# A change to a kernel

A Trainium2 kernel in raw Bass. Each change is traced through the code before it is run; then its result is given, and at the end why.

## The inputs

From the reference program:

~~~python
kernel_name = 'mk_decoder_preln_d1_seqx_r8_77fd4f'
~~~

The reference program's inputs, by name, type and shape:

~~~text
x: float32 [8, 128, 128]
ctx_1024: float32 [8, 128, 128]
mask_Bx1xSxS2_bk1: bool [8, 1, 128, 128]
L0_attn_Wq_w: float32 [128, 128]
L0_attn_Wq_b: float32 [128]
L0_attn_Wk_w: float32 [128, 128]
L0_attn_Wk_b: float32 [128]
L0_attn_Wv_w: float32 [128, 128]
L0_attn_Wv_b: float32 [128]
L0_attn_convq_w: float32 [128, 128, 3]
L0_attn_convq_b: float32 [128]
L0_attn_convk_w: float32 [128, 128, 3]
L0_attn_convk_b: float32 [128]
L0_attn_qproj_w: float32 [128, 256]
L0_attn_qproj_b: float32 [128]
L0_attn_kproj_w: float32 [128, 256]
L0_attn_kproj_b: float32 [128]
L0_attn_tau1_w: float32 [256, 1, 3]
L0_attn_tau1_b: float32 [256]
L0_attn_tau2_w: float32 [16, 256, 1]
L0_attn_tau2_b: float32 [16]
L0_attn_del1_w: float32 [256, 1, 3]
L0_attn_del1_b: float32 [256]
L0_attn_del2_w: float32 [16, 256, 1]
L0_attn_del2_b: float32 [16]
L0_attn_out_w: float32 [128, 128]
L0_attn_out_b: float32 [128]
L0_xattn_Wq: float32 [128, 128]
L0_xattn_bq: float32 [128]
L0_xattn_Wk: float32 [128, 128]
L0_xattn_bk: float32 [128]
L0_xattn_Wv: float32 [128, 128]
L0_xattn_bv: float32 [128]
L0_xattn_Wo: float32 [128, 128]
L0_xattn_bo: float32 [128]
L0_ffn_router_w: float32 [64, 128]
L0_ffn_e_bias: float32 [64]
L0_ffn_Wg: float32 [64, 128, 64]
L0_ffn_Wu: float32 [64, 128, 64]
L0_ffn_Wd: float32 [64, 64, 128]
L0_ffn_SWg: float32 [128, 128]
L0_ffn_SWu: float32 [128, 128]
L0_ffn_SWd: float32 [128, 128]
~~~

## The kernel

This version passes the check below. Parts that the changes do not touch are left out, as marked.

~~~python
from contextlib import ExitStack
import concourse.bass as bass
from concourse import mybir
F32 = mybir.dt.float32
F32R = mybir.dt.float32r
F16 = mybir.dt.float16
BF16 = mybir.dt.bfloat16
I32 = mybir.dt.int32
U8 = mybir.dt.uint8
ALU = mybir.AluOpType
ACT = mybir.ActivationFunctionType
AX = mybir.AxisListType
P = 128
B = 8
T = B * P
H, DK = 16, 8
G = 4
J = H // G
HALF = T // 2
E, I = 64, 64
PAIRS = E * I // P
GE = 8
TOP_GROUPS, TOP_K = 4, 8
ROUTE_SCALE = 2.5
# ... lines 25 to 36 stand in the diff
PACK_A = dict(ident=P, woT=P, ones_rows=1, wqT=P, wkT=P, wvT=P, cq=3 * P, ck=3 * P, qp1T=P, qp2T=P, kp1T=P, kp2T=P,
              tau1=6, tau1b=2, del1=6, del1b=2, tau2T=32, del2T=32,
              bq=1, bk=1, cqb=1, ckb=1, qpb=1, kpb=1, tau2b=1, bv=P, bo=P, del2b=H)
PACK_B = dict(wq=P, wk=P, wv=P, wo=P, bq=1, bk=1, bv=P, bo=P, routerT=E, e_bias=E)
# ... lines 41 to 46 left out
def decoder_layer(nc, x, ctxT, mask, pack_a, pack_b, w3, outT):
    cols_a, n_a = columns(PACK_A)
    cols_b, n_b = columns(PACK_B)
    with ExitStack() as ctx:
        def sb(name, shape, dt=F32):
            return ctx.enter_context(nc.sbuf_tensor(name, shape, dt))
        def sem(name):
            return ctx.enter_context(nc.semaphore(name))
        bank = [ctx.enter_context(nc.psum_tensor(f"bank{i}", [P, 512], F32)) for i in range(8)]
        kept = cols_a["ones_rows"][1]
        pa = sb("pa", [P, max(n_a, kept + E * I // 2)])
# ... lines 58 to 61 left out
        ring = sb("ring", [P, RING, 3, P])
        xres = sb("xres", [P, B, P])
# ... lines 64 to 72 stand in the diff
        identr = sb("identr", [P, P], F32R)
        warm = sb("warm", [P, 1])
# ... lines 75 to 81 stand in the diff
        probs = conv[:, :, :, :].rearrange("p a b t -> p (a b t)").rearrange("p (i j t) -> p i j t", i=8, j=J)
        tau2r = sb("tau2r", [P, 2, H, DK])
# ... lines 84 to 88 left out
        khl = [sb(f"khl{n}", [P, 2, B, P], F32R) for n in range(2)]
        pick = sb("pick", [P, 4, G, P], F32R)
        qst = sb("qst", [P, G, B, P], F32R)
        kst = [sb(f"kst{n}", [P, G, B, P], F32R) for n in range(2)]
        kbd = sb("kbd", [P, 2, G, J, P], F32R)
        qbd = sb("qbd", [P, 2, G, J, P], F32R)
# ... lines 95 to 101 stand in the diff
        xhl = khl[1][:, :, :, :].rearrange("p a b t -> p a (b t)")
        flat_tau, flat_q = (t[:, :, :].rearrange("p b t -> p (b t)") for t in (tauT, qc))
        flat_k = kin[:, :, :].rearrange("p b t -> p (b t)")
        HB, HE = B // 2, B // 2 * E
        sc = flat_tau[:, 0:2 * HE].rearrange("p (b e) -> p b e", b=B)
        masked, replaced = (flat_tau[:, HE * i:HE * i + HE].rearrange("p (b e) -> p b e", b=HB) for i in (2, 3))
        gcmp = flat_q[:, 0:3 * HE].rearrange("p (i b g f) -> p i b g f", i=3, b=HB, g=GE)
        coef = flat_q[:, 3 * HE:4 * HE].rearrange("p (b e) -> p b e", b=HB)
# ... lines 110 to 126 stand in the diff
        ld_x, ld_a, ld_b, ld_ctx, ld_mask = (sem(f"ld_{n}") for n in ("x", "a", "b", "ctx", "mask"))
        ld_w = [sem(f"ld_w{i}") for i in range(RING)]
        dve_step = sem("dve_step")
# ... lines 130 to 132 left out
        xn_ready = sem("xn_ready")
# ... lines 134 to 175 left out
        scores_ready = sem("scores_ready")
        coef_ready = sem("coef_ready")
        coefT_done = sem("coefT_done")
        coefT_ready = sem("coefT_ready")
        xhi_ready = sem("xhi_ready")
        xlo_ready = sem("xlo_ready")
        x3T_ready = sem("x3T_ready")
        whigu_ready = sem("whigu_ready")
        wlogu_ready = sem("wlogu_ready")
        whid_ready = sem("whid_ready")
        wlod_ready = sem("wlod_ready")
        rows_ready = sem("rows_ready")
        ones_ready = sem("ones_ready")
        sel_ready = sem("sel_ready")
        bank4_zeroed = sem("bank4_zeroed")
        values_scaled = sem("values_scaled")
        coefb_done = sem("coefb_done")
        gate_done = sem("gate_done")
        up_done = sem("up_done")
        silu_done = sem("silu_done")
        gu_done = sem("gu_done")
        h_done = sem("h_done")
        hhi_ready = sem("hhi_ready")
        hlo_ready = sem("hlo_ready")
        down_done = sem("down_done")
# ... lines 201 to 205 left out
            def link(ins):
                ins.then_inc(step, 1)
                count[0] += 1
                eng.wait_ge(step, count[0])
            return link, count
        def normalise(eng, link, n, lo, hi, fused):
            v, y, a, vh = (nwt[:, i, lo:hi] for i in range(4))
            eng.wait_ge(stats_ready, B * n + hi)
            link(eng.tensor_scalar(v, mv[:, lo:hi, 1], EPS, None, ALU.add))
            link(eng.tensor_scalar(vh, v, -0.5, None, ALU.mult))
            link(eng.tensor_scalar(y.bitcast(I32), v.bitcast(I32), -0.5, RSQRT_MAGIC, ALU.mult, ALU.add))
            for _ in range(3):
                link(eng.tensor_tensor(a, vh, y, ALU.mult))
                link(eng.tensor_tensor(a, a, y, ALU.mult))
                if fused:
                    link(eng.scalar_tensor_tensor(out=y, in0=a, scalar=1.5, in1=y, op0=ALU.add, op1=ALU.mult))
                else:
                    link(eng.tensor_scalar(a, a, 1.5, None, ALU.add))
                    link(eng.tensor_tensor(y, y, a, ALU.mult))
            if n > 0:
                eng.wait_ge(xT_done, 2 * n - 1 + lo // 4)
            for b in range(lo, hi):
                eng.tensor_scalar(xn[:, b, :], xres[:, b, :], mv[:, b, 0:1], nwt[:, 1, b:b + 1],
                                  ALU.subtract, ALU.mult).then_inc(xn_ready, 1)
        def add_bias(eng, bias, lo, hi, done):
            eng.wait_ge(xn_ready, done)
            eng.tensor_tensor(xres[:, lo:hi, :], xres[:, lo:hi, :],
                              bias.unsqueeze(1).broadcast_to([P, hi - lo, P]), ALU.add).then_inc(bias_added, 1)
        def wait(eng, signal, value):
            if not isinstance(value, int) or value > 0:
                eng.wait_ge(signal, value)
# ... lines 237 to 252 stand in the diff
            sp.dma_start(pa[:, 0:n_a], pack_a).then_inc(ld_a, 16)
            sp.dma_start(ctxs[:, :, :], ctxT.rearrange("p (b t) -> p b t", b=B)).then_inc(ld_ctx, 16)
            sp.dma_start(pb[:, :], pack_b).then_inc(ld_b, 16)
            sp.dma_start(masku[:, :, :], mask.rearrange("b q k -> q b k")).then_inc(ld_mask, 16)
            w3v = w3.rearrange("p (n m c) -> p n m c", m=3, c=P)
            for pair in range(RING):
                sp.dma_start(ring[:, pair, :, :], w3v[:, pair, :, :]).then_inc(ld_w[pair], 16)
            sp.wait_ge(rows_ready, 3)
            for s in range(1, STEPS):
                n, b = s // B, s % B
                sp.wait_ge(kst_ready, G * (2 * n + b // 4 + 1))
                wait(sp, scored, G * (s - 1))
# ... lines 265 to 280 stand in the diff
            sp.wait_ge(stored, 32)
        @block.tensor
        def _(pe):
# ... lines 284 to 287 left out
            def turn_inputs(n, c, out):
                for b in range(4 * c, 4 * c + 4):
                    pe.wait_ge(xn_ready, B * n + b + 1)
                    last = pe.transpose(out[:, P * (b % 4):P * (b % 4) + P], xn[:, b, :], ident)
                last.then_inc(xT_done, 1)
# ... lines 293 to 313 left out
            for c in range(2):
                for k in range(3):
                    last = mm(bank[5 + c][:, :], foldq[:, k, :], half(qin, c, k), k == 0, k == 2)
# ... lines 317 to 319 left out
            for c in range(2):
                for r in range(2):
                    last = mm(bank[3 + c][:, :], tau2r[:, r, :, :], conv[:, r, 4 * c:4 * c + 4, :], r == 0, r == 1)
                last.then_inc(tau_done, 1)
            pe.wait_ge(in_copied, 4)
            for c in range(2):
                for k in range(3):
                    last = mm(bank[7 - 7 * c][:, :], foldk[:, k, :], half(kin, c, k), k == 0, k == 2)
# ... lines 328 to 330 left out
            def values(n, c, out):
                for b in range(4 * c, 4 * c + 4):
                    last = mm(out[:, P * (b % 4):P * (b % 4) + P], xnT[:, b, 1:1 + P] if n == 0 else ctxs[:, b, :],
# ... lines 334 to 348 left out
            for b in range(B):
                for r in range(2):
                    last = mm(bank[3][:, H * b:H * b + H], conv[:, 2 + r, b, :], pa[:, d0 + H * r:d0 + H * r + H],
# ... lines 352 to 426 left out
            def turn_on(s):
                pe.wait_ge(normed, s + 1)
                pe.transpose(bank[6][:, 0:P], on[:, :, :].rearrange("p h d -> p (h d)"), ident)\
                    .then_inc(on_turned, 1)
            def project(s):
                pe.wait_ge(on_copied, s + 1)
                mm(bank[6][:, P:2 * P], onT[:, :], A("woT") if s < B else Bw("wo")).then_inc(projected, 1)
# ... lines 434 to 448 left out
            def router_scores(c, out):
                pe.wait_ge(x3T_ready, c + 1)
                for b in range(4 * c, 4 * c + 4):
                    last = mm(out[:, E * (b % 4):E * (b % 4) + E], xnT[:, b, 1:1 + P], pb[:, r0:r1])
                last.then_inc(logits_done, 1)
# ... lines 454 to 463 left out
            for s in range(STEPS + 1):
# ... lines 465 to 531 left out
                    second_inputs(inputs)
                if s == STEPS - 2:
# ... lines 534 to 608 stand in the diff
            def half(t, c, shift=0):
                return t[:, 4 * c:4 * c + 4, shift:shift + P]
            def four(b):
                return bank[b][:, :].rearrange("p (b t) -> p b t", b=4)
            def copy_inputs(n, c, b):
                act.wait_ge(xT_done, 2 * n + c + 1)
                act.activation(half(xnT, c, 1), four(b), ACT.Copy).then_inc(xT_copied, 1)
# ... lines 616 to 619 left out
            def first_taps(n, w, bias):
                for r in range(2):
                    w0, b0 = cols_a[w][0] + 3 * r, cols_a[bias][0] + r
                    act.activation(conv[:, 2 * n + r, :, :], xnT[:, :, 0:P], ACT.Identity,
                                   bias=pa[:, b0:b0 + 1], scale=pa[:, w0:w0 + 1]).then_inc(conv_part, 1)
            def gelu(n):
                for r in range(2):
                    act.wait_ge(conv_done, 2 * n + r + 1)
                    act.activation(conv[:, 2 * n + r, :, :], conv[:, 2 * n + r, :, :], ACT.Gelu).then_inc(gelu_done, 1)
            def biased(dst, n, bias, banks):
                for c in range(2):
                    act.wait_ge(in_done, 2 * n + c + 1)
                    act.activation(half(dst, c, 1), four(banks[c]), ACT.Identity, bias=A(bias)).then_inc(in_copied, 1)
# ... lines 633 to 666 left out
            for j in range(2):
                r = slice(32 * j, 32 * j + 32)
                last = act.activation(kbd[r, 0, :, j, :], kst[0][r, :, 0, :].bitcast(F32), ACT.Copy)
# ... lines 670 to 680 left out
            def copy_on(s):
                act.wait_ge(on_turned, s + 1)
                wait(act, projected, s)
                act.activation(onT[:, :], bank[6][:, 0:P], ACT.Copy).then_inc(on_copied, 1)
            def exponential(s, g):
                i = G * s + g
                act.wait_ge(scoredT, i + 1)
                wait(act, pv_done, i - 7)
                act.activation(probs[:, i % 8, :, :].rearrange("p j t -> p (j t)"), bank[2 + i % 2][:, :],
                               ACT.Exp, scale=SCALE).then_inc(exped, 1)
            def queries_with_max(s):
                act.wait_ge(max_turned, s + 1)
                wait(act, scoredT, G * (s - 1))
                for j in range(2):
                    r = slice(32 * j, 32 * j + 32)
                    last = act.activation(qbd[r, s % 2, :, j, :], bank[5][r, :].rearrange("p (g t) -> p g t", g=G),
                                          ACT.Copy)
                last.then_inc(qbd_high, 1)
            def expert_inputs(c, b):
                act.wait_ge(xT_done, 4 + c + 1)
                act.activation(half(xnT, c, 1), four(b), ACT.Copy).then_inc(x3T_ready, 1)
                act.activation(xhl[:, 0, HALF * c:HALF * c + HALF].rearrange("p (b t) -> p b t", b=4),
# ... lines 703 to 713 stand in the diff
            def later_stacked(what, n, c, g):
                if what == "q":
                    act.wait_ge(q_stacked, G * c + g + 1)
                    act.activation(half(qst[:, g, :, :], c), four(7), ACT.Copy).then_inc(qst_ready, 1)
                elif what == "k":
                    stacked_keys(n, c, g)
            for s in range(STEPS + 1):
                inputs, making = {6: 0, 10: 1}.get(s), {7: 0, 11: 1}.get(s)
                more = [lambda e=e: later_stacked(*e) for e in AT_STEP.get(s, [])]
                if s < STEPS:
# ... lines 724 to 726 left out
                if making is not None:
                    act.wait_ge(q_done, 3 + making)
                    act.activation(half(qhl[:, 0, :, :], making), four(7), ACT.Identity, bias=Bw("bq"))\
# ... lines 730 to 741 left out
                if s < STEPS:
# ... lines 743 to 745 left out
                if s < STEPS:
# ... lines 747 to 751 left out
                if s == STEPS - 2:
                    expert_inputs(0, 7)
# ... lines 754 to 792 stand in the diff
            link, steps = chain(dve, dve_step)
            def stats_of(b):
# ... lines 795 to 798 left out
            def four(b):
                return bank[b][:, :].rearrange("p (b t) -> p b t", b=4)
            dve.wait_ge(ld_x, 16)
            for b in range(B):
                dve.bn_stats(stats[:, b, :], xres[:, b, :]).then_inc(dve_step, 1)
            steps[0] += B
            dve.wait_ge(dve_step, steps[0])
            for b in range(B):
                dve.bn_aggr(mv[:, b, :], stats[:, b, :]).then_inc(stats_ready, 1)
            normalise(dve, link, 0, 0, B, True)
            dve.wait_ge(ld_a, 16)
            t0 = cols_a["tau2T"][0]
            dve.tensor_copy(tau2r[:, :, :, :].rearrange("p r h d -> p (r h) d"),
                            pa[:, t0:t0 + 2 * H].unsqueeze(2).broadcast_to([P, 2 * H, DK])).then_inc(const_ready, 1)
# ... lines 813 to 830 left out
            for m, at in ((0, S_HI), (0, S_LO), (1, S_MID), (2, S_HI), (2, S_MID), (3, S_LO)):
                rows = pick[:, m, :, :].rearrange("p g r -> p (g r)").rearrange("p (h r) -> p h r", h=H)
                dve.wait_ge(rows_ready, 3)
                last = dve.tensor_copy(rows[:, :, at:at + DK], ident.rearrange("p (h d) -> p h d", h=H))
# ... lines 835 to 839 left out
            def values(n, c, bias, b0):
                dve.wait_ge(v_done, 2 * n + c + 1)
                for b in range(4 * c, 4 * c + 4):
                    last = dve.tensor_tensor(
# ... lines 844 to 872 left out
            for j in range(2, J):
                r = slice(32 * j, 32 * j + 32)
                last = dve.tensor_copy(kbd[r, 0, :, j, :], kst[0][r, :, 0, :].bitcast(F32))
# ... lines 876 to 882 left out
            def split_max(s):
                dve.wait_ge(maxed, G * s + G)
                wait(dve, max_turned, s)
                cols = negmax[:, :, :].rearrange("p g (j c) -> p g j c", j=J)
                link(dve.tensor_copy(cols[:, :, :, 0:1].bitcast(F32R), rawmax[:, s % 2, :, :].unsqueeze(3)))
                dve.tensor_tensor(cols[:, :, :, 1:2], rawmax[:, s % 2, :, :].unsqueeze(3), cols[:, :, :, 0:1],
                                  ALU.subtract).then_inc(max_split, 1)
            def queries_with_max(s):
                dve.wait_ge(max_turned, s + 1)
                wait(dve, scoredT, G * (s - 1))
                for j in range(2, J):
                    r = slice(32 * j, 32 * j + 32)
                    last = dve.tensor_copy(qbd[r, s % 2, :, j, :], bank[5][r, :].rearrange("p (g t) -> p g t", g=G))
                last.then_inc(qbd_ready, 1)
            def norm(s):
                dve.wait_ge(o_turned, s + 1)
                o = bank[6][:, :].rearrange("p (h c) -> p h c", h=H)
                link(dve.reciprocal(rec[:, :].unsqueeze(2), o[:, :, DK:DK + 1]))
                wait(dve, on_turned, s)
                dve.tensor_tensor(on[:, :, :], o[:, :, 0:DK], rec[:, :].unsqueeze(2).broadcast_to([P, H, DK]),
                                  ALU.mult).then_inc(normed, 1)
            def add_residual(s):
                b = s % B
                dve.wait_ge(projected, s + 1)
                dve.wait_ge(bias_added, 1 if s < B else 2 + b // 4)
# ... lines 908 to 930 stand in the diff
                taken[0] += n
                return flat_k[:, taken[0] - n:taken[0]]
            pairs = lambda w: scratch(NG * w).rearrange("p (n e) -> p n e", e=w)
# ... lines 934 to 978 stand in the diff
                dve.wait_ge(dve_step, steps[0])
                for b in range(HB):
# ... lines 981 to 996 stand in the diff
                dve.wait_ge(q_stacked, G * (2 + c) + g + 1)
                dve.tensor_copy(half(qst[:, g, :, :], c), four(5)).then_inc(qst_odd, 1)
# ... lines 999 to 1001 left out
            dve.tensor_tensor(edelta[:, :, :], bank[3][:, 0:B * H].rearrange("p (b h) -> p b h", b=B),
                              A("del2b").unsqueeze(1).broadcast_to([P, B, H]), ALU.add).then_inc(delta_sum, 1)
# ... lines 1004 to 1011 left out
            for s in range(STEPS + 1):
                ahead = s + 1 < STEPS
# ... lines 1014 to 1024 left out
                if ahead and not early:
                    c = 0 if s == 7 else 1
                    dve.wait_ge(qhi_ready, 3 + c)
                    dve.scalar_tensor_tensor(out=half(qhl[:, 1, :, :], c), in0=four(7), scalar=Bw("bq"),
                                             in1=half(qhl[:, 0, :, :], c).bitcast(F32), op0=ALU.add,
                                             op1=ALU.subtract).then_inc(qlo_ready, 1)
# ... lines 1031 to 1035 left out
                elif ahead:
                    second_stacked(c, 1)
                    maximum(s + 1, 0)
# ... lines 1039 to 1045 stand in the diff
                    maximum(s + 1, 2)
# ... lines 1047 to 1079 stand in the diff
                pool.memset(t[:, :, 0:1], 0.0).then_inc(pads_ready, 1)
                pool.memset(t[:, :, P + 1:P + 2], 0.0).then_inc(pads_ready, 1)
            pool.memset(kbd[:, :, :, :, :].bitcast(F32), 0.0).then_inc(rows_ready, 1)
            pool.memset(pick[:, :, :, :].bitcast(F32), 0.0).then_inc(rows_ready, 1)
            for v in vs:
# ... lines 1085 to 1089 left out
            for g in range(1, GE):
# ... lines 1091 to 1094 left out
            pool.tensor_scalar(maskb[:, :, :], masku[:, :, :], MASKED, None, ALU.mult).then_inc(mask_ready, 1)
            link, steps = chain(pool, pool_step)
            pool.wait_ge(delta_ready, 2)
            pool.wait_ge(v_copied, 2)
            v0 = vs[0][:, :, :, :].rearrange("p b h d -> p (b h) d")
            pool.tensor_tensor(v0, v0, edelta[:, :, :].rearrange("p b h -> p (b h)").unsqueeze(2)
                               .broadcast_to([P, B * H, DK + 1]), ALU.mult).then_inc(values_scaled, 1)
# ... lines 1102 to 1104 left out
            link(pool.tensor_tensor(i2[:, :], ident[:, 0:E], ident[:, E:2 * E], ALU.add))
            pool.tensor_copy(sel[:, :, :], i2[:, :].unsqueeze(2).broadcast_to([P, E, I])).then_inc(sel_ready, 1)
            pool.wait_ge(ld_b, 16)
# ... lines 1108 to 1126 stand in the diff
    import concourse.bacc as bacc
    from concourse.bass_utils import run_bass_kernel_spmd
# ... lines 1129 to 1133 left out
    row = lambda v: np.broadcast_to(v.reshape(1, -1), (P, v.size))
    taps = lambda w: w.transpose(0, 2, 1).reshape(P, 3 * P)
    second = lambda w: w.reshape(H, P, 2).transpose(1, 2, 0).reshape(P, 2 * H)
    part_a = dict(
        ident=np.eye(P, dtype=np.float32),
        ones_rows=col(np.float32(np.arange(P) % 32 < 2)), wqT=att("Wq_w").T, wkT=att("Wk_w").T, wvT=att("Wv_w").T,
        cq=taps(att("convq_w")), ck=taps(att("convk_w")),
        qp1T=att("qproj_w")[:, :P].T, qp2T=att("qproj_w")[:, P:].T,
        kp1T=att("kproj_w")[:, :P].T, kp2T=att("kproj_w")[:, P:].T,
# ... lines 1143 to 1169 left out
~~~

## The check

Each version is built for the chip and then run in the instruction-level simulator with its race detector on. The run must end, and the outputs must be finite and agree with the reference within bounds. A version can fail by a data race, a semaphore race, a deadlock, NaN or inf, wrong values, a read of memory that it has not written, or a refusal by the build. The simulator fills memory that was never written with NaN and refuses most reads of bytes that still belong to an earlier tile.

## Change 1, to the kernel above

~~~diff
--- before.py
+++ after.py
@@ -25,12 +25,12 @@
 EPS = 1e-5
 STEPS = 2 * B
 S_HI, S_MID, S_LO = 2, 2 + DK, 2 + 2 * DK
-UNITS = 2 * (PAIRS + 1)
+PER_HALF = PAIRS + 1
+UNITS = 2 * PER_HALF
 LAG = 3
-RING = 4
-PEELED = 4
+RING = 8
 BODY = 8
-TRIPS = 7
+LOOPS = ((8, 3), (40, 3))
 SCALE = DK ** -0.5
 MASKED = -1e15 / SCALE
 RSQRT_MAGIC = 1597463007.0
@@ -64,9 +64,8 @@
         xnT = sb("xnT", [P, B, P + 2])
         qin = sb("qin", [P, B, P + 2])
         kin = sb("kin", [P, B, P + 2])
-        two = sb("two", [P, 2, B, P])
-        ctxs = two[:, 0, :, :]
-        xn = two[:, 1, :, :]
+        ctxs = sb("ctxs", [P, B, P])
+        xn = sb("xn", [P, B, P])
         masku = sb("masku", [P, B, P], U8)
         maskb = sb("maskb", [P, B, P], BF16)
         identb = sb("identb", [P, P], BF16)
@@ -75,7 +74,8 @@
         stats = sb("stats", [P, B, 6])
         mv = sb("mv", [P, B, 2])
         nwt = sb("nwt", [P, 4, B])
-        foldq = sb("foldq", [P, 3, P])
+        oT = sb("oT", [P, G, P])
+        foldq = oT[:, 0:3, :]
         foldk = sb("foldk", [P, 3, P])
         foldb = sb("foldb", [P, 2])
         conv = sb("conv", [P, 4, B, P])
@@ -95,7 +95,6 @@
         vs = [sb(f"vs{n}", [P, B, H, DK + 1]) for n in range(2)]
         rawmax = sb("rawmax", [P, 2, G, J])
         negmax = sb("negmax", [P, G, P])
-        oT = sb("oT", [P, G, P])
         on = sb("on", [P, H, DK])
         rec = sb("rec", [P, H])
         onT = sb("onT", [P, P])
@@ -110,17 +109,19 @@
         sfc = flat_k[:, 0:HE].rearrange("p (b g e) -> p b g e", b=HB, g=GE)
         low = sb("low", [P, GE, GE])
         top8 = sb("top8", [P, B, 8])
-        chl = sb("chl", [P, B, 2, E], F16)
+        halves = conv[:, :, :, :].rearrange("p a b t -> p (a b t)").bitcast(F16)
+        chl = halves[:, 2 * T:3 * T].rearrange("p (b a e) -> p b a e", b=B, a=2)
         identh = sb("identh", [P, P], F16)
-        cT = sb("cT", [P, T], F16)
+        cT = halves[:, 3 * T:4 * T]
         sel = pa[:, kept:kept + E * I // 2].bitcast(F16).rearrange("p (e i) -> p e i", e=E)
         i2 = sb("i2", [P, E])
-        parts = khl[0][:, :, :, :].rearrange("p a b t -> p (a b) t")
-        whigu, wlogu = (parts[:, 4 * i:4 * i + 4, :].rearrange("p (k m) c -> p k m c", k=2) for i in range(2))
-        whid, wlod = (parts[:, 8 + 2 * i:10 + 2 * i, :] for i in range(2))
+        parts = kst[0][:, :, :, :].rearrange("p g b t -> p (g b) t")
+        whigu, wlogu = (parts[:, 8 * i:8 * i + 8, :].rearrange("p (k m) c -> p k m c", k=4) for i in range(2))
+        whid, wlod = (parts[:, 16 + 4 * i:20 + 4 * i, :] for i in range(2))
         sg = qin[:, :, 0:P]
         gu = conv[:, 0, :, :]
-        hx = two[:, :, :, :].rearrange("p i (c b) t -> p (i c) b t", c=2)
+        hx = [vs[i // 2][:, :, :, :].rearrange("p b h d -> p (b h d)")[:, HALF * (i % 2):HALF * (i % 2) + HALF]
+              .rearrange("p (b t) -> p b t", b=4) for i in range(4)]
         outs = qc[:, :, :].rearrange("p (c b) t -> p c (b t)", c=2)
         hhi = qbd[:, 0, :, :, :].rearrange("p g j t -> p g (j t)")
         hlo = qbd[:, 1, :, :, :].rearrange("p g j t -> p g (j t)")
@@ -237,16 +238,20 @@
         LATER = [(what, 0, 1, g) for g in range(G) for what in "qk"] + [("k", 1, c, g) for c in range(2) for g in range(G)]
         LATER[8:8], LATER[11:11] = [("v", 1, 0, 0)], [("v", 1, 1, 0)]
         AT_STEP = {0: LATER[0:4], 1: LATER[4:8], 2: LATER[8:11], 3: LATER[11:14], 4: LATER[14:16], 5: LATER[16:18]}
-        def loaded(pair, k):
-            return 16 * (pair // RING) + 16 if isinstance(pair, int) else 4 * (pair - k) + 16 * (k // RING) + 16
-        def over_units(eng, body, last):
-            for n in range(PEELED):
-                body(0, n)
-            with eng.Fori(0, TRIPS) as it:
-                for k in range(PEELED, PEELED + BODY):
-                    body(it, k)
-            for n in range(PEELED + BODY * TRIPS, last):
-                body(0, n)
+        def loaded(it, k):
+            return 16 * it + (16 * (k // RING) + 16)
+        def over_units(eng, body, last, first=0):
+            n = first
+            for start, trips in LOOPS:
+                if n <= start:
+                    for k in range(n, start):
+                        body(0, k)
+                    with eng.Fori(0, trips) as it:
+                        for k in range(start, start + BODY):
+                            body(it, k)
+                    n = start + BODY * trips
+            for k in range(n, last):
+                body(0, k)
         @block.sync
         def _(sp):
             sp.dma_start(xres[:, :, :], x.rearrange("(b p) d -> p b d", p=P)).then_inc(ld_x, 16)
@@ -265,16 +270,14 @@
                 for j in range(J):
                     sp.dma_start(kbd[32 * j:32 * j + 32, s % 2, :, j, :].bitcast(F32),
                                  kst[n][32 * j:32 * j + 32, :, b, :].bitcast(F32)).then_inc(kbd_ready[s % 2], 16)
-            def load(pair, slot):
-                sp.wait_ge(wlogu_ready, pair + (1 - RING))
-                sp.wait_ge(wlod_ready, pair + (1 - RING))
-                src = w3v[:, pair, :, :] if isinstance(pair, int) else w3v[:, bass.ds(pair, 1), :, :]\
+            def load(it, k):
+                n, pair = BODY * it + k, BODY * it + k % PER_HALF
+                sp.wait_ge(wlogu_ready, n + (1 - RING))
+                sp.wait_ge(wlod_ready, n + (1 - RING))
+                src = w3v[:, pair, :, :] if isinstance(it, int) else w3v[:, bass.ds(pair, 1), :, :]\
                     .rearrange("p o m c -> p (o m) c")
-                sp.dma_start(ring[:, slot, :, :], src).then_inc(ld_w[slot], 16)
-            with sp.Fori(0, (PAIRS - RING) // RING) as it:
-                for k in range(RING):
-                    load(RING * it + (RING + k), k)
-            load(PAIRS, PAIRS % RING)
+                sp.dma_start(ring[:, k % RING, :, :], src).then_inc(ld_w[k % RING], 16)
+            over_units(sp, load, UNITS, RING)
             for c in range(2):
                 sp.wait_ge(out_copied, c + 1)
                 sp.dma_start(outT[:, HALF * c:HALF * c + HALF], outs[:, c, :]).then_inc(stored, 16)
@@ -534,75 +537,81 @@
                     turn_inputs(2, 0, bank[7])
                 if s == STEPS - 1:
                     router_scores(0, bank[7])
-                if s >= 1:
+                if 1 <= s < STEPS:
                     turn_on(s - 1)
             def accumulate_residual(b):
                 pe.wait_ge(residual, B + b + 1)
                 pe.matmul(bank[b // 4][:, P * (b % 4):P * (b % 4) + P], xres[:, b, :], ident,
                           start=(b % 4 == 0), stop=False, skip_group_check=True)
-            def products(pair, n, k):
-                c, w = k % 2, k // 2 % 2
+            def products(it, k):
+                n, c, w, p = BODY * it + k, k // PER_HALF, k % 4, k % 2
                 xh, xl = xhl[:, 0, HALF * c:HALF * c + HALF], xhl[:, 1, HALF * c:HALF * c + HALF]
-                if c == 0:
-                    pe.wait_ge(wlogu_ready, pair + 1)
+                pe.wait_ge(wlogu_ready, n + 1)
                 for m, (out, signal, used) in enumerate((
-                        (bank[2 + c], gate_done, silu_done), (bank[4 + c], up_done, gu_done))):
+                        (bank[2 + p], gate_done, silu_done), (bank[4 + p], up_done, gu_done))):
                     wait(pe, used, n + (-1))
                     mm(out[:, :], whigu[:, w, m, :], xh, True, False)
                     mm(out[:, :], whigu[:, w, m, :], xl, False, False)
                     mm(out[:, :], wlogu[:, w, m, :], xh, False, True).then_inc(signal, 1)
-            project(STEPS - 1)
+            def turn_coefficients(c):
+                pe.wait_ge(coef_ready, c + 1)
+                for b in range(4):
+                    last = pe.transpose(bank[1][:, :].bitcast(F16)[:, P * b:P * b + P],
+                                        chl[:, 4 * c + b, :, :].rearrange("p a e -> p (a e)"), identh[:, :])
+                last.then_inc(coefT_done, 1)
             pe.wait_ge(xhi_ready, 1)
             pe.wait_ge(xlo_ready, 1)
             pe.wait_ge(exped, G * STEPS)
             pe.wait_ge(o_copied, STEPS)
-            products(0, 0, 0)
+            products(0, 0)
+            turn_on(STEPS - 1)
+            products(0, 1)
+            project(STEPS - 1)
             pe.wait_ge(maxed, G * STEPS)
-            for b in range(B):
+            for b in range(4):
                 accumulate_residual(b)
-            turn_inputs(2, 1, bank[3])
-            router_scores(1, bank[7])
-            pe.wait_ge(xhi_ready, 2)
-            pe.wait_ge(xlo_ready, 2)
-            def turn_coefficients(c):
-                pe.wait_ge(coef_ready, c + 1)
-                for b in range(4 * c, 4 * c + 4):
-                    last = pe.transpose(bank[7][:, :].bitcast(F16)[:, P * b:P * b + P],
-                                        chl[:, b, :, :].rearrange("p a e -> p (a e)"), identh[:, :])
-                last.then_inc(coefT_done, 1)
             def unit(it, k):
-                n, pair = BODY * it + k, BODY // 2 * it + k // 2
+                n, p = BODY * it + k, k % 2
                 peeled = isinstance(it, int)
-                c, w = k % 2, k // 2 % 2
-                if not peeled or n < UNITS:
-                    if peeled and n == 2:
-                        pe.wait_ge(scores_ready, 2)
-                        turn_coefficients(0)
-                    if peeled and n == 3:
-                        turn_coefficients(1)
-                    if not peeled or n > 0:
-                        products(pair, n, k)
-                    if peeled and n == 2:
-                        pe.wait_ge(coefT_ready, 1)
-                        pe.wait_ge(sel_ready, 1)
-                    if peeled and n == 3:
-                        pe.wait_ge(coefT_ready, 2)
-                    if not peeled or n >= 2:
-                        wait(pe, h_done, n + (-3))
-                        e0 = BODY * it + (2 * (k // 2) - 2)
-                        pe.matmul(bank[6 + c][:, :], sel[:, bass.ds(e0, 2), :].rearrange("p e i -> p (e i)"),
-                                  cT[:, HALF * c:HALF * c + HALF], start=True, stop=True).then_inc(coefb_done, 1)
+                if peeled and n == 1:
+                    turn_coefficients(0)
+                if peeled and n == PER_HALF - 1:
+                    pe.wait_ge(scores_ready, 2)
+                    turn_coefficients(1)
+                if peeled and n == PER_HALF:
+                    pe.wait_ge(xlo_ready, 2)
+                if not peeled or 2 <= n < UNITS:
+                    products(it, k)
+                if peeled and n == 1:
+                    pe.wait_ge(coefT_ready, 1)
+                    pe.wait_ge(sel_ready, 1)
+                    pe.wait_ge(residual, STEPS)
+                    pe.wait_ge(scores_ready, 1)
+                if peeled and n == PER_HALF + 1:
+                    pe.wait_ge(coefT_ready, 2)
+                    for b in range(4, B):
+                        accumulate_residual(b)
+                if not peeled or (n < UNITS and n % PER_HALF):
+                    c = k // PER_HALF
+                    wait(pe, h_done, n + (-1))
+                    e0 = 2 * BODY * it + (2 * (k - PER_HALF * c) - 2)
+                    pe.matmul(bank[6 + p][:, :], sel[:, bass.ds(e0, 2), :].rearrange("p e i -> p (e i)"),
+                              cT[:, HALF * c:HALF * c + HALF], start=True, stop=True).then_inc(coefb_done, 1)
                 if not peeled or n >= LAG:
-                    d, kd = BODY * it + (k - LAG), k - LAG
-                    c, w = kd % 2, kd // 2 % 2
-                    if c == 0:
-                        pe.wait_ge(wlod_ready, BODY // 2 * it + (kd // 2 + 1))
+                    kd = k - LAG
+                    w = kd % 4
+                    pe.wait_ge(wlod_ready, BODY * it + (kd + 1))
                     pe.wait_ge(hlo_ready, BODY * it + (kd + 1))
-                    acc, stop = bank[c][:, :], peeled and d >= UNITS - 2
-                    pe.matmul(acc, whid[:, w, :], hhi[:, kd % 4, :], start=False, stop=False, skip_group_check=True)
-                    pe.matmul(acc, whid[:, w, :], hlo[:, kd % 4, :], start=False, stop=False, skip_group_check=True)
-                    pe.matmul(acc, wlod[:, w, :], hhi[:, kd % 4, :], start=False, stop=stop,
+                    acc, stop = bank[kd // PER_HALF][:, :], peeled and kd % PER_HALF == PER_HALF - 1
+                    pe.matmul(acc, whid[:, w, :], hhi[:, w, :], start=False, stop=False, skip_group_check=True)
+                    pe.matmul(acc, whid[:, w, :], hlo[:, w, :], start=False, stop=False, skip_group_check=True)
+                    pe.matmul(acc, wlod[:, w, :], hhi[:, w, :], start=False, stop=stop,
                               skip_group_check=True).then_inc(down_done, 1)
+                if peeled and n == 4:
+                    turn_inputs(2, 1, bank[1])
+                if peeled and n == 6:
+                    pe.wait_ge(xhi_ready, 2)
+                    router_scores(1, bank[1])
             over_units(pe, unit, UNITS + LAG)
         @block.scalar
         def _(act):
@@ -703,11 +712,14 @@
                                four(b), ACT.Copy).then_inc(xhi_ready, 1)
             def router_scores(c):
                 act.wait_ge(logits_done, c + 1)
-                act.activation(sc[:, 4 * c:4 * c + 4, :].rearrange("p b e -> p (b e)"), bank[7][:, 0:HE],
+                act.activation(sc[:, 4 * c:4 * c + 4, :].rearrange("p b e -> p (b e)"), bank[7 - 6 * c][:, 0:HE],
                                ACT.Sigmoid).then_inc(scores_ready, 1)
-            def high_gate_up(pair, k):
-                act.wait_ge(ld_w[k % RING], loaded(pair, k))
-                act.activation(whigu[:, k % 2, :, :], ring[:, k % RING, 0:2, :], ACT.Copy).then_inc(whigu_ready, 1)
+            def high_gate_up(it, k):
+                act.wait_ge(ld_w[k % RING], loaded(it, k))
+                act.activation(whigu[:, k % 4, :, :], ring[:, k % RING, 0:2, :], ACT.Copy).then_inc(whigu_ready, 1)
+            def high_down(it, k):
+                act.wait_ge(ld_w[k % RING], loaded(it, k))
+                act.activation(whid[:, k % 4, :], ring[:, k % RING, 2, :], ACT.Copy).then_inc(whid_ready, 1)
             def second_stacked(c, g):
                 act.wait_ge(q_stacked, G * (2 + c) + g + 1)
                 act.activation(half(qst[:, g, :, :], c), four(7), ACT.Copy).then_inc(qst_ready, 1)
@@ -754,39 +766,42 @@
                 if s == STEPS - 1:
                     router_scores(0)
                     high_gate_up(0, 0)
-                    high_gate_up(1, 1)
+                    high_gate_up(0, 1)
+                    high_gate_up(0, 2)
                 if s >= 1:
                     copy_on(s - 1)
-            expert_inputs(1, 3)
-            router_scores(1)
             def unit(it, k):
-                n, pair, c = BODY * it + k, BODY // 2 * it + k // 2, k % 2
+                n, p = BODY * it + k, k % 2
+                peeled = isinstance(it, int)
                 act.wait_ge(gate_done, n + 1)
                 wait(act, gu_done, n + (-1))
-                act.activation(sg[:, 4 * c:4 * c + 4, :], four(2 + c), ACT.Silu).then_inc(silu_done, 1)
-                if c == 0 and (not isinstance(it, int) or 0 < pair < PAIRS):
-                    wait(act, up_done, n)
-                    high_gate_up(pair + 1, k // 2 + 1)
-                if not isinstance(it, int) or n > 0:
+                act.activation(sg[:, 4 * p:4 * p + 4, :], four(2 + p), ACT.Silu).then_inc(silu_done, 1)
+                if not peeled or 1 <= n < UNITS - 2:
+                    wait(act, up_done, n + (-1))
+                    high_gate_up(it, k + 2)
+                wait(act, down_done, n + (-3))
+                high_down(it, k)
+                if not peeled or n > 0:
                     high_product(it, k - 1)
-                if isinstance(it, int) and n in (1, 2):
-                    act.wait_ge(coefT_done, n)
-                    tokens = slice(HALF * (n - 1), HALF * n)
-                    act.activation(cT[:, tokens], bank[7][:, :].bitcast(F16)[:, tokens], ACT.Copy)\
+                if peeled and n in (0, PER_HALF - 1):
+                    c = n // (PER_HALF - 1)
+                    act.wait_ge(coefT_done, c + 1)
+                    act.activation(cT[:, HALF * c:HALF * c + HALF], bank[1][:, :].bitcast(F16)[:, 0:HALF], ACT.Copy)\
                         .then_inc(coefT_ready, 1)
+                if peeled and n == 4:
+                    expert_inputs(1, 1)
+                if peeled and n == 6:
+                    router_scores(1)
+                if peeled and n == UNITS - 1:
+                    high_product(it, k)
             def high_product(it, k):
-                n, c = BODY * it + k, k % 2
-                if isinstance(it, int) and n < 2:
-                    act.wait_ge(gu_done, n + 1)
-                else:
-                    act.wait_ge(h_done, BODY * it + (k - 1))
+                act.wait_ge(h_done, BODY * it + (k + 1))
                 wait(act, down_done, BODY * it + (k - 3))
-                act.activation(hhi[:, k % 4, :].rearrange("p (b t) -> p b t", b=4), hx[:, k % 4, :, :],
+                act.activation(hhi[:, k % 4, :].rearrange("p (b t) -> p b t", b=4), hx[k % 4],
                                ACT.Copy).then_inc(hhi_ready, 1)
             over_units(act, unit, UNITS)
-            high_product(0, UNITS - 1)
-            for c in range(2):
-                act.wait_ge(down_done, UNITS - 1 + c)
+            for c in range(2):
+                act.wait_ge(down_done, PER_HALF * (c + 1))
                 act.activation(outs[:, c, :], bank[c][:, :], ACT.Copy).then_inc(out_copied, 1)
         @block.vector
         def _(dve):
@@ -908,23 +923,10 @@
                 dve.tensor_tensor(xres[:, b, :], xres[:, b, :], bank[6][:, P:2 * P], ALU.add).then_inc(residual, 1)
                 dve.wait_ge(residual, s + 1)
                 stats_of(b)
-            def low_gate_up(pair, k):
-                dve.wait_ge(whigu_ready, pair + 1)
-                dve.tensor_tensor(wlogu[:, k % 2, :, :], ring[:, k % RING, 0:2, :], whigu[:, k % 2, :, :].bitcast(F32),
+            def low_gate_up(it, k):
+                dve.wait_ge(whigu_ready, BODY * it + (k + 1))
+                dve.tensor_tensor(wlogu[:, k % 4, :, :], ring[:, k % RING, 0:2, :], whigu[:, k % 4, :, :].bitcast(F32),
                                   ALU.subtract).then_inc(wlogu_ready, 1)
-            def down_weights(pair, k):
-                dve.wait_ge(ld_w[k % RING], loaded(pair, k))
-                dve.tensor_copy(whid[:, k % 2, :], ring[:, k % RING, 2, :]).then_inc(whid_ready, 1)
-                dve.wait_ge(whid_ready, pair + 1)
-                dve.tensor_tensor(wlod[:, k % 2, :], ring[:, k % RING, 2, :], whid[:, k % 2, :].bitcast(F32),
-                                  ALU.subtract).then_inc(wlod_ready, 1)
-            def product(n, k, out):
-                c = k % 2
-                dve.wait_ge(silu_done, n + 1)
-                dve.wait_ge(up_done, n + 1)
-                return dve.tensor_tensor(out, sg[:, 4 * c:4 * c + 4, :], four(4 + c), ALU.mult).then_inc(gu_done, 1)
-            def shared_unit(n):
-                product(n, n, hx[:, n, :, :])
             NG = HB * GE
             taken = [HE]
             def scratch(n):
@@ -934,45 +936,42 @@
             a4, b4 = pairs(4), pairs(4)
             rounds = [(w, [pairs(w) for _ in range(4)]) for w in (2, 1)]
             gs, rank, chosen, wsum = scratch(NG).rearrange("p (b g) -> p b g", g=GE), scratch(NG), scratch(NG), scratch(HB)
-            def tournament(c):
-                bs = slice(HB * c, HB * c + HB)
+            half_of = lambda c: slice(HB * c, HB * c + HB)
+            def score_with_bias(c):
                 dve.wait_ge(scores_ready, c + 1)
-                link(dve.tensor_tensor(sfc[:, :, :, :].rearrange("p b g e -> p b (g e)"), sc[:, bs, :],
+                link(dve.tensor_tensor(sfc[:, :, :, :].rearrange("p b g e -> p b (g e)"), sc[:, half_of(c), :],
                                        Bw("e_bias").unsqueeze(1).broadcast_to([P, HB, E]), ALU.add))
-                s8 = sfc[:, :, :, :].rearrange("p b g e -> p (b g) e")
-                dve.tensor_tensor(a4, s8[:, :, 0:4], s8[:, :, 4:8], ALU.max).then_inc(dve_step, 1)
-                steps[0] += 1
+            s8 = sfc[:, :, :, :].rearrange("p b g e -> p (b g) e")
+            def first_round(c):
+                link(dve.tensor_tensor(a4, s8[:, :, 0:4], s8[:, :, 4:8], ALU.max))
                 link(dve.tensor_tensor(b4, s8[:, :, 0:4], s8[:, :, 4:8], ALU.min))
+            def last_rounds(c):
                 hi, lo = a4, b4
                 for width, (nh, t1, t2, nl) in rounds:
-                    for out, half_of, op in ((nh, hi, ALU.max), (t1, hi, ALU.min), (t2, lo, ALU.max)):
-                        dve.tensor_tensor(out, half_of[:, :, 0:width], half_of[:, :, width:2 * width], op)\
-                            .then_inc(dve_step, 1)
-                        steps[0] += 1
-                    dve.wait_ge(dve_step, steps[0])
+                    link(dve.tensor_tensor(t1, hi[:, :, 0:width], hi[:, :, width:2 * width], ALU.min))
+                    link(dve.tensor_tensor(t2, lo[:, :, 0:width], lo[:, :, width:2 * width], ALU.max))
+                    link(dve.tensor_tensor(nh, hi[:, :, 0:width], hi[:, :, width:2 * width], ALU.max))
                     link(dve.tensor_tensor(nl, t1, t2, ALU.max))
                     hi, lo = nh, nl
                 link(dve.tensor_tensor(gs, hi[:, :, 0].rearrange("p (b g) -> p b g", g=GE),
                                        lo[:, :, 0].rearrange("p (b g) -> p b g", g=GE), ALU.add))
-            def choose_groups(c):
-                flat = lambda i: gcmp[:, i, :, :, :].rearrange("p b g f -> p (b g) f")
+            f2 = lambda i: gcmp[:, i, :, :, :].rearrange("p b g f -> p b (g f)")
+            def compare_groups(c):
                 other = gs.unsqueeze(2).broadcast_to([P, HB, GE, GE])
                 own = gs.unsqueeze(3).broadcast_to([P, HB, GE, GE])
-                dve.tensor_tensor(gcmp[:, 0, :, :, :], other, own, ALU.is_gt).then_inc(dve_step, 1)
-                steps[0] += 1
+                link(dve.tensor_tensor(gcmp[:, 0, :, :, :], other, own, ALU.is_gt))
                 link(dve.tensor_tensor(gcmp[:, 1, :, :, :], other, own, ALU.is_equal))
+            def rank_groups(c):
                 dve.wait_ge(ones_ready, 3 + GE)
                 lowb = low[:, :, :].rearrange("p g f -> p (g f)").unsqueeze(1).broadcast_to([P, HB, GE * GE])
-                f2 = lambda i: gcmp[:, i, :, :, :].rearrange("p b g f -> p b (g f)")
                 link(dve.tensor_tensor(f2(2), f2(1), lowb, ALU.mult))
                 link(dve.tensor_tensor(f2(0), f2(0), f2(2), ALU.add))
-                link(dve.tensor_reduce(rank, flat(0), AX.X, ALU.add))
+            def mask_groups(c):
+                link(dve.tensor_reduce(rank, gcmp[:, 0, :, :, :].rearrange("p b g f -> p (b g) f"), AX.X, ALU.add))
                 link(dve.tensor_scalar(chosen, rank, TOP_GROUPS - 0.5, None, ALU.is_lt))
-                s8 = sfc[:, :, :, :].rearrange("p b g e -> p (b g) e")
-                m3 = masked[:, :, :].rearrange("p b (g e) -> p (b g) e", g=GE)
-                link(dve.tensor_tensor(m3, s8, chosen.unsqueeze(2).broadcast_to([P, NG, E // GE]), ALU.mult))
-            def choose_experts(c):
-                bs = slice(HB * c, HB * c + HB)
+                link(dve.tensor_tensor(masked[:, :, :].rearrange("p b (g e) -> p (b g) e", g=GE), s8,
+                                       chosen.unsqueeze(2).broadcast_to([P, NG, E // GE]), ALU.mult))
+            def pick_eight(c):
                 for b in range(HB):
                     dve.max(top8[:, b, :], masked[:, b, :]).then_inc(dve_step, 1)
                 steps[0] += HB
@@ -981,16 +980,19 @@
                     dve.match_replace(replaced[:, b, :], top8[:, b, :], masked[:, b, :], -3e38).then_inc(dve_step, 1)
                 steps[0] += HB
                 dve.wait_ge(dve_step, steps[0])
+            def keep_scores(c):
                 link(dve.tensor_tensor(coef[:, :, :], replaced[:, :, :], masked[:, :, :], ALU.not_equal))
-                link(dve.tensor_tensor(coef[:, :, :], coef[:, :, :], sc[:, bs, :], ALU.mult))
+                link(dve.tensor_tensor(coef[:, :, :], coef[:, :, :], sc[:, half_of(c), :], ALU.mult))
+            def sum_scores(c):
                 link(dve.tensor_reduce(wsum, coef[:, :, :], AX.X, ALU.add))
                 link(dve.tensor_scalar(wsum, wsum, 1e-20, None, ALU.add))
                 link(dve.reciprocal(wsum, wsum))
                 link(dve.tensor_scalar(wsum, wsum, ROUTE_SCALE, None, ALU.mult))
+            def coefficients(c):
                 link(dve.tensor_tensor(coef[:, :, :], coef[:, :, :], wsum.unsqueeze(2).broadcast_to([P, HB, E]),
                                        ALU.mult))
-                link(dve.tensor_copy(chl[:, bs, 0, :], coef[:, :, :]))
-                dve.tensor_tensor(chl[:, bs, 1, :], coef[:, :, :], chl[:, bs, 0, :], ALU.subtract)\
+                link(dve.tensor_copy(chl[:, half_of(c), 0, :], coef[:, :, :]))
+                dve.tensor_tensor(chl[:, half_of(c), 1, :], coef[:, :, :], chl[:, half_of(c), 0, :], ALU.subtract)\
                     .then_inc(coef_ready, 1)
                 dve.wait_ge(coef_ready, c + 1)
             def second_stacked(c, g):
@@ -1039,7 +1041,9 @@
                     maximum(s + 1, 1)
                     second_stacked(c, 3)
                 if s == STEPS:
-                    tournament(0)
+                    score_with_bias(0)
+                    first_round(0)
+                    last_rounds(0)
                 if s >= 1:
                     norm(s - 1)
                 if ahead and not early:
@@ -1047,33 +1051,40 @@
                     maximum(s + 1, 3)
                 if s == STEPS - 1:
                     low_gate_up(0, 0)
-                    low_gate_up(1, 1)
-                    down_weights(0, 0)
-            choose_groups(0)
+                    low_gate_up(0, 1)
+                    low_gate_up(0, 2)
+            compare_groups(0)
+            rank_groups(0)
+            mask_groups(0)
             add_residual(STEPS - 1)
-            normalise(dve, link, 2, 4, B, True)
-            choose_experts(0)
-            tournament(1)
-            choose_groups(1)
-            shared_unit(0)
-            shared_unit(1)
-            choose_experts(1)
+            pick_eight(0)
+            keep_scores(0)
+            sum_scores(0)
+            coefficients(0)
             def unit(it, k):
-                n, pair, c = BODY * it + k, BODY // 2 * it + k // 2, k % 2
-                if isinstance(it, int) and n < 2:
-                    return
-                product(n, k, gu[:, 4 * c:4 * c + 4, :])
-                if c == 0 and (not isinstance(it, int) or pair < PAIRS):
-                    low_gate_up(pair + 1, k // 2 + 1)
-                if c == 1:
-                    wait(dve, down_done, n + (-3))
-                    down_weights(pair, k // 2)
+                n, p = BODY * it + k, k % 2
+                peeled = isinstance(it, int)
+                dve.wait_ge(silu_done, n + 1)
+                dve.wait_ge(up_done, n + 1)
+                dve.tensor_tensor(gu[:, 4 * p:4 * p + 4, :], sg[:, 4 * p:4 * p + 4, :], four(4 + p), ALU.mult)\
+                    .then_inc(gu_done, 1)
+                if not peeled or 1 <= n < UNITS - 2:
+                    low_gate_up(it, k + 2)
                 dve.wait_ge(gu_done, n + 1)
-                dve.wait_ge(coefb_done, n + (-1))
                 wait(dve, hlo_ready, n + (-3))
-                dve.tensor_tensor(hx[:, k % 4, :, :], gu[:, 4 * c:4 * c + 4, :], four(6 + c), ALU.mult)\
-                    .then_inc(h_done, 1)
-            over_units(dve, unit, UNITS)
+                if peeled and n % PER_HALF == 0:
+                    dve.tensor_copy(hx[k % 4], gu[:, 4 * p:4 * p + 4, :]).then_inc(h_done, 1)
+                else:
+                    dve.wait_ge(coefb_done, n + (0 if k < PER_HALF else -1))
+                    dve.tensor_tensor(hx[k % 4], gu[:, 4 * p:4 * p + 4, :], four(6 + p), ALU.mult)\
+                        .then_inc(h_done, 1)
+            SECOND_ROUTER = {8: score_with_bias, 10: first_round, 12: last_rounds, 14: compare_groups, 16: rank_groups,
+                             18: mask_groups, 20: pick_eight, 22: keep_scores, 24: sum_scores, 26: coefficients}
+            for k in range(PER_HALF - 1):
+                unit(0, k)
+                if k in SECOND_ROUTER:
+                    SECOND_ROUTER[k](1)
+            over_units(dve, unit, UNITS, PER_HALF - 1)
         @block.gpsimd
         def _(pool):
             for t in (xnT, qin, kin):
@@ -1108,19 +1119,27 @@
             for c in range(2):
                 normalise(pool, link, 1, 4 * c, 4 * c + 4, False)
                 add_bias(pool, Bw("bo"), 4 * c, 4 * c + 4, B + 4 * c + 4)
-            normalise(pool, link, 2, 0, 4, False)
-            for c in range(2):
+            def low_inputs(c):
                 pool.wait_ge(xhi_ready, c + 1)
                 pool.wait_ge(x3T_ready, c + 1)
                 pool.tensor_tensor(xhl[:, 1, HALF * c:HALF * c + HALF].rearrange("p (b t) -> p b t", b=4),
                                    xnT[:, 4 * c:4 * c + 4, 1:1 + P],
                                    xhl[:, 0, HALF * c:HALF * c + HALF].bitcast(F32).rearrange("p (b t) -> p b t", b=4),
                                    ALU.subtract).then_inc(xlo_ready, 1)
+            normalise(pool, link, 2, 0, 4, False)
+            low_inputs(0)
+            normalise(pool, link, 2, 4, B, False)
             def unit(it, k):
-                pool.wait_ge(hhi_ready, BODY * it + (k + 1))
-                pool.tensor_tensor(hlo[:, k % 4, :].rearrange("p (b t) -> p b t", b=4), hx[:, k % 4, :, :],
+                n = BODY * it + k
+                pool.wait_ge(whid_ready, n + 1)
+                pool.tensor_tensor(wlod[:, k % 4, :], ring[:, k % RING, 2, :], whid[:, k % 4, :].bitcast(F32),
+                                   ALU.subtract).then_inc(wlod_ready, 1)
+                pool.wait_ge(hhi_ready, n + 1)
+                pool.tensor_tensor(hlo[:, k % 4, :].rearrange("p (b t) -> p b t", b=4), hx[k % 4],
                                    hhi[:, k % 4, :].bitcast(F32).rearrange("p (b t) -> p b t", b=4),
                                    ALU.subtract).then_inc(hlo_ready, 1)
+                if isinstance(it, int) and n == 5:
+                    low_inputs(1)
             over_units(pool, unit, UNITS)
 def kernel(**inputs):
     import numpy as np
~~~

### Trace

1. Hunks in order.
   - Constants: UNITS = 66, PER_HALF = 33, RING = 8, loops over 8..31 and 40..63.
   - `two` splits into `ctxs` and `xn`; `foldq` aliases `oT`.
   - `chl` and `cT` move into `conv`; the weight parts move to `kst[0]` with four slots; `hx` moves into `vs`.
   - `loaded`, `over_units` and the SP `load` run per unit.
   - PE: new tail; coefficients, turned inputs and second logits go through bank 1.
   - ACT: takes `high_down`, new unit order.
   - DVE: router split into pieces, the second half spread over units 8 to 26.
   - Pool: takes `wlod` and `normalise(2,4,B)`; its `low_inputs(1)` moves into unit 5.

2. Loop indices. PE runs 0..7 peeled, 8..31 looped, 32..39 peeled, 40..63 looped, 64..68 peeled. SP starts at 8, so nothing is peeled before its first loop. DVE does 0..31 in Python, then `over_units(..., 32)` skips the first loop because 32 > 8. Every unit occurs once. `PER_HALF` divisions use k alone: loop one has k = 8..15 and loop two k = 40..47, each within one half for all trips. Pair in loop two is 8·it + 7..14, at most 30; units 64 and 65 give 31 and 32.

3. Ring. Slot k%8 is constant over trips because BODY = 8. `loaded` for unit 8it+k is 16·it + 16·(k//8) + 16; unit 18 (it=1, k=10) gives 48, the third load. `load` waits `wlogu_ready` and `wlod_ready` at n-7, so unit n-8 has been read by ACT (whose results feed both), DVE and Pool. Could a later DMA satisfy an earlier wait on `ld_w`? Both ACT waits for unit n-8 precede those signals, so no two loads of a slot are in flight together.

4. Space. The ring adds 6144 B; `foldq` gives back 1536, `chl` 2048 and `cT` 2048. Growth is 512 B per partition, small; the full total cannot be formed from the printed lines.

5. Aliases.
   - `foldq` in `oT`: rows 0..2 of 4, both F32. `oT` is first refilled from attention results, after later matmuls on PE, and the Trainium skill says matmuls complete in program order. The `oT` writer itself is left out.
   - `conv` as F16 has 8192 elements. `chl` 2048..3071 and `cT` 3072..4095 are float words 1024..2047; `gu` is 0..1023: disjoint. These were `probs`; DVE writes `chl` after `projected` 16, behind every PV matmul.
   - `kst[0]` has 32 rows and 24 are used. Its last attention readers are the kbd DMAs of s = 7 and PE's `scoresT` matmuls of s = 7; the new writes come at s = 15, after those blocks were scored.
   - `hx`: each `vs` has 1152 floats and two slices of 512 fit. `vs[1]` is last read by PV of s = 15, and PE waits `o_copied` 16 before `products(0, 0)`.

6. PE start. Does delaying `turn_on(15)` behind `products(0, 0)` form a cycle? The product needs whigu and wlogu 1, made at s = 15, and `xlo_ready` 1, which needs only stats for blocks 0..3. None needs `on_turned` 16. Then `normed` 16, `products(0, 1)` and `project` follow; ACT's `copy_on(15)` supplies `on_copied`. Banks 2..5 are free by `exped` 64, `o_copied` 16 and the scoring that consumed the bank 5 queries. Banks 0 and 1 are covered by `maxed` 64.

7. First trips. At n=1 `turn_coefficients(0)` needs `coef_ready` 1, which DVE produces before its units; `add_residual(15)` there needs the already issued project. ACT unit 0 copies bank 1 to `cT`; PE waits `coefT_ready` 1. Bank 7 is safe by `scores_ready` 1 and bank 6 by `residual` 16. The n=1 matmul uses e0 = 0.

8. Bank 1 chain. At n=4 `turn_inputs(2, 1, bank[1])` follows `coefT_ready` 1 and waits `xn_ready` 24, from Pool before its unit 0. ACT unit 4 waits `xT_done` 6 and reads bank 1 twice. At n=6 PE waits `xhi_ready` 2, the second read, before writing logits. At n=32 it waits `scores_ready` 2 before transposing coefficients, and at n=34 `coefT_ready` 2 before `accumulate_residual(4..7)`, whose b=4 starts the bank afresh. The first half-1 down product is kd=33 at n=36. The bank is handed over each time.

9. Cycle at 4 to 6? ACT unit 4 reaches its wait after `high_product(3)`, needing `h_done` 4, hence DVE unit 3 and `coefb_done` 3. PE unit 4 needs `h_done` 3, and down(1) needs `hlo_ready` 2. Neither needs ACT past unit 4. Pool blocks in unit 5 on `xhi_ready` 2, given by ACT unit 4. PE's half-1 product waits `xlo_ready` 2 only at n=33. No cycle appears.

10. Steady state, n=20. PE products wait `silu_done` and `gu_done` 19, freeing the banks of unit 18. ACT writes whigu of unit 22 after `up_done` 19, so unit 18 has read that slot. DVE writes wlogu 22 after `up_done` 21. `high_down` waits `down_done` 17, so whid slot 0's unit 16 is finished; Pool's wlod inherits this through `whid_ready`. hhi of unit 19 waits `down_done` 16. `hx` waits `hlo_ready` 17, behind both readers. `gu` reuse is ordered: ACT at unit 19 waited `h_done` 19 before silu 20.

11. Coefficient counts. Units 1..32 give `coefb_done` n; unit 33 gives none; unit 34 gives 33, matching DVE's n-1 for k ≥ 33. PE's `h_done` n-1 covers the bank's user n-2. DVE unit 33 copies with no wait, matching the missing matmul.

12. Router pieces. DVE k=8 waits `scores_ready` 2 from ACT unit 6, and k=26 gives `coef_ready` 2, before PE's unit 32 needs it. Links are all outside `Fori`, so the counts are constants. In `last_rounds` t1 and t2 are complete before `nl`. No two pieces share live scratch with a unit.

13. Pool. The non-fused form of `normalise` already ran there for n=1. Its `xT_done` wait is 3 + 1 = 4, so old `xn` blocks are turned. `wlod` reads SBUF only, as GpSimd must. Its xn write no longer shares bytes with `hx`.

14. Last trip. ACT refills whigu up to n=63 (unit 65); `high_product(0, 65)` is inside unit 65. Down products stop at kd=32 (n=35) and kd=65 (n=68), both peeled. Output copies wait `down_done` 33 and 66.

15. Weighing: the riskiest new access is bank 1 serving four uses before its accumulation, closed by `coefT_ready`, `xhi_ready` 2, `scores_ready` 2 and `coefT_ready` 2. The residual doubt is unseen lines and the space total. The forecast is a pass.

Verdict before the run: it passes the check (chance of passing: 82 in 100).

### Result

The version passed the check.

## Why change 1 passed

A near version failed with a data race:

~~~text
RaceCondition: Single-core race (core 0)
WRITE(two) without proper synchronization with prior op READ(two) which is PE instruction #825, but this WRITE is only synchronized with PE instructions through #811.
Prior Instruction I-1710 :  PE Matmult wait:S[xn_ready]>=21 out=[dt.float32@bank1_set:[[512, 128], [1, 128]]] in=[dt.float32@pa_set:[[2305, 128], [1, 128]], dt.float32@two_set+1536:[[2048, 128], [1, 128]]] start_tensor_calc=True stop_tensor_calc=True is_transpose=True tile_size=(128, 128) tile_position=(0, 0) 
[cut]
~~~

From that version to this one:

~~~diff
--- before.py
+++ after.py
@@ -65,7 +65,6 @@
         qin = sb("qin", [P, B, P + 2])
         kin = sb("kin", [P, B, P + 2])
-        two = sb("two", [P, 2, B, P])
-        ctxs = two[:, 0, :, :]
-        xn = two[:, 1, :, :]
+        ctxs = sb("ctxs", [P, B, P])
+        xn = sb("xn", [P, B, P])
         masku = sb("masku", [P, B, P], U8)
         maskb = sb("maskb", [P, B, P], BF16)
@@ -122,5 +121,6 @@
         sg = qin[:, :, 0:P]
         gu = conv[:, 0, :, :]
-        hx = two[:, :, :, :].rearrange("p i (c b) t -> p (i c) b t", c=2)
+        hx = [vs[i // 2][:, :, :, :].rearrange("p b h d -> p (b h d)")[:, HALF * (i % 2):HALF * (i % 2) + HALF]
+              .rearrange("p (b t) -> p b t", b=4) for i in range(4)]
         outs = qc[:, :, :].rearrange("p (c b) t -> p c (b t)", c=2)
         hhi = qbd[:, 0, :, :, :].rearrange("p g j t -> p g (j t)")
@@ -798,5 +798,5 @@
                 act.wait_ge(h_done, BODY * it + (k + 1))
                 wait(act, down_done, BODY * it + (k - 3))
-                act.activation(hhi[:, k % 4, :].rearrange("p (b t) -> p b t", b=4), hx[:, k % 4, :, :],
+                act.activation(hhi[:, k % 4, :].rearrange("p (b t) -> p b t", b=4), hx[k % 4],
                                ACT.Copy).then_inc(hhi_ready, 1)
             over_units(act, unit, UNITS)
@@ -1074,8 +1074,8 @@
                 wait(dve, hlo_ready, n + (-3))
                 if peeled and n % PER_HALF == 0:
-                    dve.tensor_copy(hx[:, k % 4, :, :], gu[:, 4 * p:4 * p + 4, :]).then_inc(h_done, 1)
+                    dve.tensor_copy(hx[k % 4], gu[:, 4 * p:4 * p + 4, :]).then_inc(h_done, 1)
                 else:
                     dve.wait_ge(coefb_done, n + (0 if k < PER_HALF else -1))
-                    dve.tensor_tensor(hx[:, k % 4, :, :], gu[:, 4 * p:4 * p + 4, :], four(6 + p), ALU.mult)\
+                    dve.tensor_tensor(hx[k % 4], gu[:, 4 * p:4 * p + 4, :], four(6 + p), ALU.mult)\
                         .then_inc(h_done, 1)
             SECOND_ROUTER = {8: score_with_bias, 10: first_round, 12: last_rounds, 14: compare_groups, 16: rank_groups,
@@ -1136,5 +1136,5 @@
                                    ALU.subtract).then_inc(wlod_ready, 1)
                 pool.wait_ge(hhi_ready, n + 1)
-                pool.tensor_tensor(hlo[:, k % 4, :].rearrange("p (b t) -> p b t", b=4), hx[:, k % 4, :, :],
+                pool.tensor_tensor(hlo[:, k % 4, :].rearrange("p (b t) -> p b t", b=4), hx[k % 4],
                                    hhi[:, k % 4, :].bitcast(F32).rearrange("p (b t) -> p b t", b=4),
                                    ALU.subtract).then_inc(hlo_ready, 1)
~~~

The place that could most easily have broken is the product buffer `hx` meeting the late transposes of `xn`. The change moves `turn_inputs(2, 1, bank[1])` into PE unit 4, after `products` and the down product of unit 1. DVE, though, writes `hx` slots 2 and 3 already in units 2 and 3.

In the near version `hx` was a view of `two`, and `xn` was `two[:, 1, :, :]`, so slots 2 and 3 were the `xn` bytes of blocks 0 to 3 and 4 to 7. The message shows it: a PE transpose waiting `xn_ready` >= 21 (block 4) reads `two_set+1536`, block 4 of `xn`, and an unordered write to `two` follows. The writer is not named, but the counts point to DVE's `hx` write for unit 3. Its waits that reach PE (`silu_done` 4, `up_done` 4, `whigu_ready` 6 in `low_gate_up(0, 5)`, `coefb_done` 3; the `hlo_ready` wait is skipped there, its value being 0) go no further than unit 3's coefficient product. From there to the first of unit 4's transposes PE issues 3 + 6 + 1 + 3 matmuls and then the transpose, 14 instructions, as from #811 to #825.

Here `xn = sb("xn", [P, B, P])` stands alone and `hx` lies in `vs[i // 2]`. Its last PE readers, the value products, precede `o_copied`, on which PE waits with `pe.wait_ge(o_copied, STEPS)` before `products(0, 0)`. The deciding rule, that a write needs a synchronised path from the prior read, comes from the message.

On a chip. No chip run of this version is shown, and a pass in the simulator leaves that open.

The trace in hindsight. The forecast was right. Step 5 decided it, with "`vs[1]` is last read by PV of s = 15, and PE waits `o_copied` 16", and step 13 with "Its xn write no longer shares bytes with `hx`". Step 13 looked at Pool's write; the sharper risk was PE's unit 4 transposes reading `xn`, which the trace did not set against `hx`.

Step 5 on `oT`, the `vs` readers and the `kst[0]` and `probs` readers rested partly on left-out lines, and step 4 formed no space total; the pass settles these for the build and the simulator only.

To carry over. When a change moves a read later on one engine, as the transposes of `xn` here, check every buffer that shares those bytes and whether its next writer waits, directly or through other engines, on the moved read itself or on a later compute instruction or drain of that engine.
